# A change to a kernel

A Trainium2 kernel in raw Bass. Each change is traced through the code before it is run; then its result is given, and at the end why.

## The inputs

The reference program's inputs, by name, type and shape:

~~~text
x: float32 [16, 512, 512]
ctx_768: float32 [16, 512, 384]
L0_xattn_W_text: float32 [512, 512]
L0_xattn_b_text: float32 [512]
L0_xattn_W_audio: float32 [384, 512]
L0_xattn_b_audio: float32 [512]
L0_xattn_W_out: float32 [512, 512]
L0_xattn_b_out: float32 [512]
L0_xattn_g1: float32 [512]
L0_xattn_beta1: float32 [512]
L0_xattn_g2: float32 [512]
L0_xattn_beta2: float32 [512]
L0_xattn_g_out: float32 [512]
L0_xattn_beta_out: float32 [512]
~~~

## The kernel

This version passes the check below.

~~~python
import concourse.bass as bass
from concourse import mybir
from contextlib import ExitStack
def cross_attention(nc, x_rows, x_cols, ctx_rows, ctx_cols, w_text, b_text, b_text_col, w_audio, w_audio_t, b_audio, b_audio_col,
                    w_out, b_out, g1, beta1, g2, beta2, g_out, beta_out, out):
    f32 = mybir.dt.float32
    f32r = mybir.dt.float32r
    ALU = mybir.AluOpType
    ACT = mybir.ActivationFunctionType
    AX = mybir.AxisListType
    P = 128
    BATCHES, _, ROWS_H = x_rows.shape
    H = w_out.shape[1]
    D = w_audio.shape[0]
    T = ROWS_H // H
    L = T * P
    KH = H // P
    KD = D // P
    assert T == 4 and KH == 4 and L == 512
    SCALE = float(H) ** -0.5
    EPS = 1e-5
    DMA = 16
    def done(b, per_batch, i):
        return b * per_batch + (i + 1)
    ctx = ExitStack()
    with ctx:
        def sb(name, shape, dt=f32):
            return ctx.enter_context(nc.sbuf_tensor(name, shape, dt))
        def sem(name):
            return ctx.enter_context(nc.semaphore(name))
        wt_hi, wt_lo = sb("wt_hi", [P, KH, H], f32r), sb("wt_lo", [P, KH, H], f32r)
        wa_hi, wa_lo = sb("wa_hi", [P, KD, H], f32r), sb("wa_lo", [P, KD, H], f32r)
        wv_hi, wv_lo = sb("wv_hi", [P, KD, H], f32r), sb("wv_lo", [P, KD, H], f32r)
        res_row = sb("res_row", [P, H])
        go_row, be_row = sb("go_row", [P, H]), sb("be_row", [P, H])
        cols = sb("cols", [P, 6, KH])
        G1, BETA1, G2, BETA2, BA, BT = range(6)
        bias_cols = sb("bias_cols", [P, 2, KH])
        ident = sb("ident", [P, P])
        ones = sb("ones", [P, P], f32r)
        same_of_32 = sb("same_of_32", [P, P])
        consts = sb("consts", [P, 4, T])
        MINUS_HALF, EPSILON, ZERO, ONE = range(4)
        w_mean = sb("w_mean", [P, KD + KH + 2])
        xT_in, cT_in = sb("xT_in", [P, KH, L]), sb("cT_in", [P, KD, L])
        c_in = sb("c_in", [P, T, D])
        y = sb("y", [P, T, H])
        xT_hi, xT_lo = sb("xT_hi", [P, KH, L], f32r), sb("xT_lo", [P, KH, L], f32r)
        cT_hi, cT_lo = sb("cT_hi", [P, KD, L], f32r), sb("cT_lo", [P, KD, L], f32r)
        c_hi, c_lo = sb("c_hi", [P, T, D], f32r), sb("c_lo", [P, T, D], f32r)
        q_raw, k_raw = sb("q_raw", [P, KH, L]), sb("k_raw", [P, KH, L])
        work = sb("work", [P, T, L])
        squares = sb("squares", [P, KH, L])
        diag_hi, diag_lo = sb("diag_hi", [P, T, P], f32r), sb("diag_lo", [P, T, P], f32r)
        qT_hi, qT_lo = sb("qT_hi", [P, KH, L], f32r), sb("qT_lo", [P, KH, L], f32r)
        kT_hi, kT_lo = sb("kT_hi", [P, KH, L], f32r), sb("kT_lo", [P, KH, L], f32r)
        pT_hi, pT_lo = sb("pT_hi", [P, T, L], f32r), sb("pT_lo", [P, T, L], f32r)
        pcT_hi, pcT_lo = cT_hi, cT_lo
        s_max, s_bias = sb("s_max", [P, T]), sb("s_bias", [P, T])
        p_sum, p_inv = sb("p_sum", [P, T]), sb("p_inv", [P, T])
        y_bn, y_mv = sb("y_bn", [P, T, 6]), sb("y_mv", [P, T, 2])
        y_var, y_rstd = sb("y_var", [P, T]), sb("y_rstd", [P, T])
        y_mr, y_bias = sb("y_mr", [P, T]), sb("y_bias", [P, T])
        bank = [ctx.enter_context(nc.psum_tensor(f"bank{i}", [P, 512], f32)) for i in range(8)]
        A, B = bank[0:4], bank[4:8]
        wt_in, wa_in = q_raw, k_raw[:, 0:KD, :]
        wo_in, waT_in = work[:, :, :], c_in[:, :, :]
        ba_cols = y[:, :, 0:P]
        ba_row, bt_row = squares[:, 0, :], squares[:, 1, :]
        audio_squares0 = xT_in
        s_wt = [sem(f"wt_landed{c}") for c in range(KH)]
        s_wa = [sem(f"wa_landed{c}") for c in range(KD)]
        s_xT0 = [sem(f"xT_of_batch0_landed{c}") for c in range(KH)]
        s_cT0 = [sem(f"cT_of_batch0_landed{c}") for c in range(KD)]
        s_wo, s_waT = sem("wo_landed"), sem("waT_landed")
        s_brows, s_rows = sem("projection_bias_rows_landed"), sem("output_rows_landed")
        s_ones, s_same = sem("ones_made"), sem("same_of_32_made")
        s_cols = sem("cols_landed")
        s_const = sem("constants_made")
        s_ident0 = sem("identity_cleared")
        s_wmean = sem("weight_means")
        s_bcent = sem("biases_centred")
        s_wthi, s_wtlo = sem("wt_hi_made"), sem("wt_lo_made")
        s_wahi, s_walo = sem("wa_hi_made"), sem("wa_lo_made")
        s_bacols = sem("ba_cols_made")
        s_wvmm, s_resmm = sem("wv_product"), sem("res_product")
        s_wvhi, s_wvlo, s_res = sem("wv_hi_made"), sem("wv_lo_made"), sem("res_row_made")
        s_xTin, s_cTin, s_cin = sem("xT_landed"), sem("cT_landed"), sem("c_landed")
        s_xin = [sem(f"x_tile{t}_landed") for t in range(T)]
        s_xThi, s_xTlo = sem("xT_hi_made"), sem("xT_lo_made")
        s_cThi, s_cTlo = sem("cT_hi_made"), sem("cT_lo_made")
        s_chi, s_clo = sem("c_hi_made"), sem("c_lo_made")
        s_xres = sem("x_plus_res")
        class Side:
            def __init__(self, name, inT, in_hi, in_lo, w_hi, w_lo, chunks, raw, hi, lo, bias, g, beta):
                self.inT, self.in_hi, self.in_lo, self.w_hi, self.w_lo = inT, in_hi, in_lo, w_hi, w_lo
                self.chunks, self.raw, self.hi, self.lo = chunks, raw, hi, lo
                self.var, self.rstd = sb(name + "_var_eps", [P, T]), sb(name + "_rstd", [P, T])
                self.folded = sb(name + "_folded", [P, L // 32])
                self.rstd_hi, self.rstd_lo = sb(name + "_rstd_hi", [P, T], f32r), sb(name + "_rstd_lo", [P, T])
                self.bias, self.g, self.beta = bias, g, beta
                self.product_made = sem(name + "_product")
                self.biased = sem(name + "_biased")
                self.squared = sem(name + "_squared")
                self.added = sem(name + "_squares_added")
                self.fold_made = sem(name + "_fold_made")
                self.summed = sem(name + "_summed")
                self.var_made = sem(name + "_var_made")
                self.rstd_made = sem(name + "_rstd_made")
                self.rstd_hi_made, self.rstd_lo_made = sem(name + "_rstd_hi_made"), sem(name + "_rstd_lo_made")
                self.diag_made = sem(name + "_diag_made")
                self.spread = sem(name + "_rstd_spread")
                self.normed = sem(name + "_normed")
                self.affine = sem(name + "_affine")
                self.hi_made, self.lo_made = sem(name + "_hi"), sem(name + "_lo")
        audio = Side("audio", cT_in, cT_hi, cT_lo, wa_hi, wa_lo, KD, k_raw, kT_hi, kT_lo, 0, G2, BETA2)
        text = Side("text", xT_in, xT_hi, xT_lo, wt_hi, wt_lo, KH, q_raw, qT_hi, qT_lo, 1, G1, BETA1)
        s_smm, s_smax, s_sbias, s_exp = (
            sem("scores_product"), sem("scores_max"), sem("scores_bias"), sem("exp_made"))
        s_pinv = sem("p_inv_made")
        s_ptr, s_phi, s_plo = sem("pT_in_psum"), sem("pT_hi_made"), sem("pT_lo_made")
        s_pcmm, s_pchi, s_pclo = sem("p_ctx_product"), sem("pcT_hi_made"), sem("pcT_lo_made")
        s_omm, s_y, s_ybn, s_ymv = (
            sem("output_product"), sem("y_summed"), sem("y_bn_stats"), sem("y_mean_var"))
        s_yvar, s_yrs, s_ymr, s_ybias = sem("y_var_made"), sem("y_rstd_made"), sem("y_mr_made"), sem("y_bias_made")
        s_yn, s_yg, s_yout = sem("y_normed"), sem("y_scaled"), sem("y_finished")
        s_yg_last, s_yout_last = sem("last_y_scaled"), sem("last_y_finished")
        s_stored = [sem(f"out_tile{t}_stored") for t in range(T)]
        block = ctx.enter_context(nc.Block())
        @block.sync
        def _(sp):
            def load_xT(b):
                sp.dma_start(xT_in[:, :, :], x_cols[b, :, :]
                             .rearrange("p (c l) -> p c l", c=KH)).then_inc(s_xTin, DMA)
            def load_cT(b):
                sp.dma_start(cT_in[:, :, :], ctx_cols[b, :, :]
                             .rearrange("p (c l) -> p c l", c=KD)).then_inc(s_cTin, DMA)
            def load_c(b):
                sp.dma_start(c_in[:, :, :], ctx_rows[b, :, :]
                             .rearrange("p (t d) -> p t d", t=T)).then_inc(s_cin, DMA)
            def load_x(b, t):
                sp.dma_start(y[:, t, :], x_rows[b, :, t * H:(t + 1) * H]).then_inc(s_xin[t], DMA)
            def store(b, t):
                sp.dma_start(out[b, :, t * H:(t + 1) * H], y[:, t, :]).then_inc(s_stored[t], DMA)
            for inp, src, w, w_src, landed, w_landed, chunks in (
                    (xT_in, x_cols, wt_in, w_text, s_xT0, s_wt, KH),
                    (cT_in, ctx_cols, wa_in, w_audio, s_cT0, s_wa, KD)):
                for c in range(chunks):
                    sp.dma_start(w[:, c, :], w_src[c * P:(c + 1) * P, :]).then_inc(w_landed[c], DMA)
                    sp.dma_start(inp[:, c, :], src[0, :, c * L:(c + 1) * L]).then_inc(landed[c], DMA)
            sp.wait_ge(s_cTlo, KD)
            load_cT(1)
            sp.wait_ge(audio.fold_made, 2)
            load_xT(1)
            sp.wait_ge(s_wvmm, KD)
            load_c(0)
            sp.wait_ge(s_resmm, 1)
            for t in range(T):
                load_x(0, t)
            def step(b, next2=True):
                if next2:
                    sp.wait_ge(s_xTlo, done(b + 1, KH, KH - 1))
                    load_xT(b + 2)
                    sp.wait_ge(s_cTlo, done(b + 1, KD, KD - 1))
                    load_cT(b + 2)
                sp.wait_ge(s_clo, done(b, T, T - 1))
                load_c(b + 1)
                for t in range(T + 1):
                    if t < T:
                        sp.wait_ge(s_yout, done(b, T, t))
                        store(b, t)
                    if t:
                        sp.wait_ge(s_stored[t - 1], DMA * (b + 1))
                        load_x(b + 1, t - 1)
            def last_stores(b):
                for t in (1, 2, 3, 0):
                    if t:
                        sp.wait_ge(s_yout_last, t)
                    else:
                        sp.wait_ge(s_yout, done(b, T, 0))
                    store(b, t)
            step(0)
            with sp.Fori(1, BATCHES - 2) as b:
                step(b)
            step(BATCHES - 2, next2=False)
            last_stores(BATCHES - 1)
            for t in range(T):
                sp.wait_ge(s_stored[t], DMA * BATCHES)
        @block.tensor
        def _(pe):
            def product(psum, pairs, chunks, before_chunk=lambda k: None, after_chunk=lambda k: None):
                for k in range(chunks):
                    before_chunk(k)
                    for n, (l, r) in enumerate(pairs):
                        last = nc.tensor.matmul(psum, l(k), r(k), start=(k == 0 and n == 0),
                                                stop=(k == chunks - 1 and n == len(pairs) - 1))
                    if k < chunks - 1:
                        after_chunk(k)
                return last
            def halves(t, left_hi, left_lo, right_hi, right_lo):
                rows = slice(t * P, (t + 1) * P)
                lh, ll = (lambda k: left_hi[:, k, rows]), (lambda k: left_lo[:, k, rows])
                rh, rl = (lambda k: right_hi[:, k, :]), (lambda k: right_lo[:, k, :])
                return [(lh, rh), (lh, rl), (ll, rh)]
            def tile_product(t, left_hi, left_lo, right_hi, right_lo, chunks, psum, before_chunk=lambda k: None):
                return product(psum, halves(t, left_hi, left_lo, right_hi, right_lo), chunks, before_chunk)
            def project_as_cut(side, banks, in_hi_made, in_lo_made, w_hi_made, w_lo_made):
                for k in range(side.chunks):
                    for n in range(3):
                        if n == 0:
                            pe.wait_ge(in_hi_made, k + 1)
                            pe.wait_ge(w_hi_made, k + 1)
                        elif n == 1:
                            pe.wait_ge(in_lo_made, k + 1)
                            pe.wait_ge(w_lo_made, k + 1)
                        for c in range(KH):
                            l, r = halves(c, side.w_hi, side.w_lo, side.in_hi, side.in_lo)[n]
                            last = nc.tensor.matmul(banks[c][:, :], l(k), r(k), start=(k == 0 and n == 0),
                                                    stop=(k == side.chunks - 1 and n == 2))
                            if k == side.chunks - 1 and n == 2:
                                last.then_inc(side.product_made, 1)
            def project(side, c, after_chunk=lambda k: None):
                product(B[c][:, :], halves(c, side.w_hi, side.w_lo, side.in_hi, side.in_lo), side.chunks,
                        after_chunk=after_chunk).then_inc(side.product_made, 1)
            def project_audio(b, reused=True):
                pe.wait_ge(s_cTlo, done(b, KD, KD - 1))
                for c in range(KH):
                    if reused:
                        pe.wait_ge(s_y, done(b - 2, T, c))
                    elif c == 0:
                        pe.wait_ge(s_wvlo, KD)
                    project(audio, c)
            def project_text(b, c, after_chunk=lambda k: None):
                pe.wait_ge(s_xTlo, done(b, KH, KH - 1))
                pe.wait_ge(audio.biased, done(b, KH, c))
                project(text, c, after_chunk)
            def sum_partitions(side, b, bank, last_reader):
                pe.wait_ge(*last_reader)
                pe.wait_ge(side.fold_made, done(b, 2, 1))
                nc.tensor.matmul(bank[:, 0:L // 32], same_of_32[:, :], side.folded[:, :], start=True,
                                 stop=True).then_inc(side.summed, 1)
            def spread(side, b, bank):
                pe.wait_ge(side.diag_made, done(b, 2, 1))
                for diag in (diag_hi, diag_lo):
                    last = nc.tensor.matmul(bank[:, :], ones[:, :], diag[:, :, :].rearrange("p t i -> p (t i)"),
                                            start=(diag is diag_hi), stop=(diag is diag_lo))
                last.then_inc(side.spread, 1)
            def set_up_product(k, left, psum, ready):
                last = nc.tensor.matmul(psum, left, wo_in[:, k, :], start=(k == 0), stop=(k == KH - 1))
                if k == KH - 1:
                    last.then_inc(ready, 1)
            def first_scores():
                pe.wait_ge(s_res, 1)
                for k in range(KH):
                    pe.wait_ge(audio.lo_made, k + 1)
                    pe.wait_ge(text.lo_made, k + 1)
                    for t in range(T):
                        for n, (l, r) in enumerate(halves(t, qT_hi, qT_lo, kT_hi, kT_lo)):
                            last = nc.tensor.matmul(A[t][:, :], l(k), r(k), start=(k == 0 and n == 0),
                                                    stop=(k == KH - 1 and n == 2))
                        if k == KH - 1:
                            last.then_inc(s_smm, 1)
            def scores(b, after_tile=lambda t: None):
                pe.wait_ge(text.lo_made, done(b, KH, 0))
                def chunk(k):
                    pe.wait_ge(audio.lo_made, done(b, KH, k))
                    if k:
                        pe.wait_ge(text.lo_made, done(b, KH, k))
                for t in range(T):
                    tile_product(t, qT_hi, qT_lo, kT_hi, kT_lo, KH, A[t][:, :],
                                 chunk if t == 0 else lambda k: None).then_inc(s_smm, 1)
                    after_tile(t)
            def transpose_probs(b, t, j, bank):
                return nc.tensor.transpose(bank[:, t * P:(t + 1) * P], work[:, t, j * P:(j + 1) * P], ident[:, :])
            def probs_t(b):
                pe.wait_ge(s_exp, done(b, T, T - 1))
                for j in range(T):
                    for t in range(T):
                        last = transpose_probs(b, t, j, A[j])
                    last.then_inc(s_ptr, 1)
            def probs_t_of_tile(b, t):
                pe.wait_ge(s_y, done(b - 1, T, T - 1))
                pe.wait_ge(s_exp, done(b, T, t))
                for j in range(T):
                    last = transpose_probs(b, t, j, B[j])
                    if t == T - 1:
                        last.then_inc(s_ptr, 1)
            def probs_ctx(b, i, by_tile=False, after_chunk=lambda k: None):
                pe.wait_ge(s_clo, done(b, T, T - 1))
                def chunk(j):
                    if by_tile or j == 0:
                        pe.wait_ge(s_plo, done(b, T, j if by_tile else T - 1))
                d = slice(i * P, (i + 1) * P)
                ch, cl = (lambda j: c_hi[:, j, d]), (lambda j: c_lo[:, j, d])
                ph, pl = (lambda j: pT_hi[:, j, :]), (lambda j: pT_lo[:, j, :])
                product(A[i][:, :], [(ch, ph), (cl, ph), (ch, pl)], T, chunk, after_chunk).then_inc(s_pcmm, 1)
            def output(b, tiles, next1=True):
                def chunk(k):
                    pe.wait_ge(s_pclo, done(b, KD, k))
                for t in tiles:
                    if next1:
                        pe.wait_ge(text.biased, done(b + 1, KH, t))
                    else:
                        pe.wait_ge(s_plo, done(b, T, T - 1))
                    tile_product(t, pcT_hi, pcT_lo, wv_hi, wv_lo, KD, B[t][:, :],
                                 chunk if t == 0 else lambda k: None).then_inc(s_omm, 1)
            project_as_cut(text, B, s_xThi, s_xTlo, s_wthi, s_wtlo)
            project_as_cut(audio, A, s_cThi, s_cTlo, s_wahi, s_walo)
            pe.wait_ge(s_waT, DMA)
            pe.wait_ge(s_wo, DMA)
            for i in range(KD):
                pe.wait_ge(text.biased, i + 1)
                for k in range(KH):
                    set_up_product(k, waT_in[:, k, i * P:(i + 1) * P], B[i][:, :], s_wvmm)
                    if (i, k) == (0, 0):
                        sum_partitions(text, 0, B[3], (text.biased, KH))
                    elif (i, k) == (1, 0):
                        pe.wait_ge(s_ones, 1)
                        spread(text, 0, B[3])
                    elif (i, k) == (2, 0):
                        sum_partitions(audio, 0, A[3], (audio.biased, KH))
                    elif (i, k) == (2, 3):
                        spread(audio, 0, A[3])
            pe.wait_ge(s_bacols, 1)
            for k in range(KH):
                set_up_product(k, ba_cols[:, k, 0:P], A[0][:, :], s_resmm)
            pe.wait_ge(s_const, 5)
            def step(b, first=False):
                if first:
                    first_scores()
                else:
                    scores(b)
                project_audio(b + 1, reused=not first)
                probs_t(b)
                project_text(b + 1, 0)
                project_text(b + 1, 1)
                sum_partitions(audio, b + 1, A[3], (s_plo, done(b, T, T - 1)))
                project_text(b + 1, 2)
                project_text(b + 1, 3, lambda k: k == 0 and spread(audio, b + 1, A[3]))
                probs_ctx(b, 0)
                probs_ctx(b, 1, after_chunk=lambda k: k == 2 and sum_partitions(
                    text, b + 1, A[3], (audio.normed, done(b + 1, KH, KH - 1))))
                probs_ctx(b, 2)
                spread(text, b + 1, A[3])
                output(b, range(T))
            def last_step(b):
                scores(b, lambda t: t > 1 and probs_t_of_tile(b, t - 2))
                probs_t_of_tile(b, T - 2)
                probs_t_of_tile(b, T - 1)
                for i in range(KD):
                    probs_ctx(b, i, by_tile=True)
                output(b, range(T), next1=False)
            step(0, first=True)
            with pe.Fori(1, BATCHES - 1) as b:
                step(b)
            last_step(BATCHES - 1)
        @block.scalar
        def _(act):
            def cut_xT(b, chunks):
                if 0 in chunks:
                    act.wait_ge(s_xTin, DMA * b)
                for c in chunks:
                    nc.scalar.activation(xT_hi[:, c, :], xT_in[:, c, :], ACT.Copy).then_inc(s_xThi, 1)
            def cut_cT(b):
                act.wait_ge(s_cTin, DMA * b)
                for c in range(KD):
                    nc.scalar.activation(cT_hi[:, c, :], cT_in[:, c, :], ACT.Copy).then_inc(s_cThi, 1)
            def first_hi(side, c, w, w_hi, w_col, landed, hi_made, w_hi_made):
                act.wait_ge(landed[c], DMA)
                nc.scalar.activation(side.in_hi[:, c, :], side.inT[:, c, :], ACT.Copy).then_inc(hi_made, 1)
                act.wait_ge(s_wmean, 2 * (w_col + c) + 2)
                nc.scalar.activation(w_hi[:, c, :], w[:, c, :], ACT.Identity,
                                     bias=w_mean[:, w_col + c:w_col + c + 1]).then_inc(w_hi_made, 1)
            def cut_c(b):
                act.wait_ge(s_cin, DMA * (b + 1))
                for t in range(T):
                    nc.scalar.activation(c_hi[:, t, :], c_in[:, t, :], ACT.Copy).then_inc(s_chi, 1)
            def first_bias(side, c, banks):
                act.wait_ge(side.product_made, c + 1)
                nc.scalar.activation(side.raw[:, c, :], banks[c][:, :], ACT.Identity,
                                     bias=bias_cols[:, side.bias, c:c + 1]).then_inc(side.biased, 1)
            def first_square(side, c, squares):
                square(side, 0, (c,), squares, first=True)
            def square(side, b, chunks, squares=squares, first=False):
                if side is text and 0 in chunks and not first:
                    act.wait_ge(audio.fold_made, done(b, 2, 1))
                for c in chunks:
                    act.wait_ge(side.biased, done(b, KH, c))
                    nc.scalar.activation(squares[:, c, :], side.raw[:, c, :], ACT.Square).then_inc(side.squared, 1)
            def variance(side, b, bank):
                act.wait_ge(side.summed, done(b, 1, 0))
                for g in range(4):
                    group = slice(32 * g, 32 * g + 32)
                    nc.scalar.activation(side.var[group, :],
                                         bank[group, 0:L // 32].rearrange("p (t g) -> p g t", g=4)[:, g, :],
                                         ACT.Identity, scale=1.0 / H,
                                         bias=consts[group, EPSILON, 0:1]).then_inc(side.var_made, 1)
            def cut_rstd(side, b):
                act.wait_ge(side.rstd_made, done(b, 1, 0))
                nc.scalar.activation(side.rstd_hi[:, :], side.rstd[:, :], ACT.Copy).then_inc(side.rstd_hi_made, 1)
            def affine_chunk(side, b, c):
                act.wait_ge(side.normed, done(b, KH, c))
                nc.scalar.activation(side.raw[:, c, :], side.raw[:, c, :], ACT.Identity,
                                     scale=cols[:, side.g, c:c + 1],
                                     bias=cols[:, side.beta, c:c + 1]).then_inc(side.affine, 1)
            def cut_chunk(side, b, c):
                act.wait_ge(side.affine, done(b, KH, c))
                nc.scalar.activation(side.hi[:, c, :], side.raw[:, c, :], ACT.Copy).then_inc(side.hi_made, 1)
            def affine(side, b, chunks=range(KH + 1)):
                for c in chunks:
                    if c < KH:
                        affine_chunk(side, b, c)
                    if c:
                        cut_chunk(side, b, c - 1)
            def exps(b, tiles):
                for t in tiles:
                    act.wait_ge(s_sbias, done(b, T, t))
                    nc.scalar.activation(work[:, t, :], A[t][:, :], ACT.Exp, scale=SCALE,
                                         bias=s_bias[:, t:t + 1],
                                         accum_out=p_sum[:, t:t + 1]).then_inc(s_exp, 1)
            def probs_hi(b, banks):
                for j in range(T):
                    act.wait_ge(s_ptr, done(b, T, j))
                    nc.scalar.activation(pT_hi[:, j, :], banks[j][:, :], ACT.Copy).then_inc(s_phi, 1)
            def probs_ctx_hi(b, i):
                act.wait_ge(s_pcmm, done(b, KD, i))
                nc.scalar.activation(pcT_hi[:, i, :], A[i][:, :], ACT.Copy).then_inc(s_pchi, 1)
            def norm_y(b, tiles=range(T), by_tile=False):
                for t in tiles:
                    if by_tile or t == 0:
                        act.wait_ge(s_ybias, done(b, 1, t))
                    nc.scalar.activation(y[:, t, :], y[:, t, :], ACT.Identity, scale=y_rstd[:, t:t + 1],
                                         bias=y_bias[:, t:t + 1]).then_inc(s_yn, 1)
            def first_audio_hi(c):
                first_hi(audio, c, wa_in, wa_hi, KH + 2, s_cT0, s_cThi, s_wahi)
            for c in range(KH):
                first_hi(text, c, wt_in, wt_hi, 0, s_xT0, s_xThi, s_wthi)
            first_audio_hi(0)
            act.wait_ge(s_wtlo, KH)
            act.wait_ge(s_bcent, 2)
            first_bias(text, 0, B)
            first_bias(text, 1, B)
            first_square(text, 0, squares)
            first_audio_hi(1)
            first_bias(text, 2, B)
            first_square(text, 1, squares)
            first_bias(text, 3, B)
            first_audio_hi(2)
            first_square(text, 2, squares)
            first_square(text, 3, squares)
            act.wait_ge(s_walo, KD)
            act.wait_ge(s_xTlo, KH)
            act.wait_ge(s_const, 4)
            first_bias(audio, 0, A)
            first_bias(audio, 1, A)
            variance(text, 0, B[3])
            first_square(audio, 0, audio_squares0)
            first_bias(audio, 2, A)
            cut_rstd(text, 0)
            first_square(audio, 1, audio_squares0)
            first_bias(audio, 3, A)
            first_square(audio, 2, audio_squares0)
            first_square(audio, 3, audio_squares0)
            affine_chunk(text, 0, 0)
            affine_chunk(text, 0, 1)
            cut_chunk(text, 0, 0)
            variance(audio, 0, A[3])
            affine_chunk(text, 0, 2)
            cut_rstd(audio, 0)
            cut_chunk(text, 0, 1)
            affine_chunk(text, 0, 3)
            cut_chunk(text, 0, 2)
            affine_chunk(audio, 0, 0)
            cut_chunk(audio, 0, 0)
            cut_chunk(text, 0, 3)
            for c in range(1, KH):
                affine_chunk(audio, 0, c)
                cut_chunk(audio, 0, c)
            for i in range(KD):
                act.wait_ge(s_wvmm, i + 1)
                nc.scalar.activation(wv_hi[:, i, :], B[i][:, :], ACT.Copy).then_inc(s_wvhi, 1)
            cut_xT(1, range(KH))
            def step(b, first=False, next1=True, next2=True):
                if next1:
                    if not first:
                        act.wait_ge(s_omm, done(b - 1, T, T - 1))
                    cut_cT(b + 1)
                if not next1:
                    cut_c(b)
                exps(b, (0,) if next1 else (0, 1))
                if not first:
                    norm_y(b - 1, (0, 1))
                exps(b, (1,) if next1 else (2,))
                if not first:
                    norm_y(b - 1, (2, 3))
                exps(b, (2, 3) if next1 else (3,))
                if not next1:
                    probs_hi(b, B)
                if next1:
                    cut_c(b)
                    square(audio, b + 1, range(KH))
                    probs_hi(b, A)
                    variance(audio, b + 1, A[3])
                    square(text, b + 1, (0,))
                    cut_rstd(audio, b + 1)
                    square(text, b + 1, (1, 2))
                    affine(audio, b + 1, (0, 1))
                    square(text, b + 1, (3,))
                    affine(audio, b + 1, (2, 3, 4))
                probs_ctx_hi(b, 0)
                if next1:
                    variance(text, b + 1, A[3])
                probs_ctx_hi(b, 1)
                if next1:
                    cut_rstd(text, b + 1)
                probs_ctx_hi(b, 2)
                if next1:
                    affine(text, b + 1)
                if next2:
                    cut_xT(b + 2, range(KH))
            step(0, first=True)
            with act.Fori(1, BATCHES - 2) as b:
                step(b)
            step(BATCHES - 2, next2=False)
            step(BATCHES - 1, next1=False, next2=False)
            norm_y(BATCHES - 1, by_tile=True)
        @block.vector
        def _(dve):
            def f(ap):
                return ap.bitcast(f32)
            def row_mean(row, col, landed, landed_at):
                dve.wait_ge(landed, landed_at)
                nc.vector.reduce_sum(w_mean[:, col:col + 1], row, AX.X).then_inc(s_wmean, 1)
                dve.wait_ge(s_wmean, 2 * col + 1)
                nc.vector.tensor_scalar(w_mean[:, col:col + 1], w_mean[:, col:col + 1], -1.0 / H, None,
                                        ALU.mult).then_inc(s_wmean, 1)
            def first_lo(side, w, w_col, w_landed, hi_made, lo_made, w_hi_made, w_lo_made):
                for c in range(side.chunks):
                    col = w_col + c
                    row_mean(w[:, c, :], col, w_landed[c], DMA)
                    dve.wait_ge(hi_made, c + 1)
                    nc.vector.tensor_tensor(side.in_lo[:, c, :], side.inT[:, c, :], f(side.in_hi[:, c, :]),
                                            ALU.subtract).then_inc(lo_made, 1)
                    dve.wait_ge(w_hi_made, c + 1)
                    nc.vector.scalar_tensor_tensor(out=side.w_lo[:, c, :], in0=w[:, c, :],
                                                   scalar=w_mean[:, col:col + 1],
                                                   in1=f(side.w_hi[:, c, :]), op0=ALU.add,
                                                   op1=ALU.subtract).then_inc(w_lo_made, 1)
            def centre_bias(side, row, column, col):
                row_mean(row, col, s_brows, 2 * DMA)
                dve.wait_ge(s_wmean, 2 * col + 2)
                nc.vector.tensor_scalar(bias_cols[:, side.bias, :], cols[:, column, :], w_mean[:, col:col + 1], None,
                                        ALU.add).then_inc(s_bcent, 1)
            def cut_xT(b, chunks):
                for c in chunks:
                    dve.wait_ge(s_xThi, done(b, KH, c))
                    nc.vector.tensor_tensor(xT_lo[:, c, :], xT_in[:, c, :], f(xT_hi[:, c, :]),
                                            ALU.subtract).then_inc(s_xTlo, 1)
            def cut_cT(b):
                for c in range(KD):
                    dve.wait_ge(s_cThi, done(b, KD, c))
                    nc.vector.tensor_tensor(cT_lo[:, c, :], cT_in[:, c, :], f(cT_hi[:, c, :]),
                                            ALU.subtract).then_inc(s_cTlo, 1)
            def cut_c(b, t):
                dve.wait_ge(s_chi, done(b, T, t))
                nc.vector.tensor_tensor(c_lo[:, t, :], c_in[:, t, :], f(c_hi[:, t, :]),
                                        ALU.subtract).then_inc(s_clo, 1)
            def add_bias(side, b, chunks, banks=B):
                for c in chunks:
                    dve.wait_ge(side.product_made, done(b, KH, c))
                    nc.vector.tensor_scalar(side.raw[:, c, :], banks[c][:, :],
                                            bias_cols[:, side.bias, c:c + 1], None,
                                            ALU.add).then_inc(side.biased, 1)
            def add_audio_squares0():
                for c in range(1, KH):
                    dve.wait_ge(audio.squared, c + 1)
                    if c > 1:
                        dve.wait_ge(audio.added, c - 1)
                    nc.vector.tensor_tensor(audio_squares0[:, 0, :], audio_squares0[:, 0, :], audio_squares0[:, c, :],
                                            ALU.add).then_inc(audio.added, 1)
            def fold(side, b, squares=squares):
                u32 = mybir.dt.uint32
                dve.wait_ge(side.added, done(b, KH - 1, KH - 2))
                nc.vector.transpose(squares[:, 1, :].bitcast(u32), squares[:, 0, :].bitcast(u32)).then_inc(side.fold_made, 1)
                dve.wait_ge(side.fold_made, done(b, 2, 0))
                nc.vector.reduce_sum(side.folded[:, :], squares[:, 1, :].rearrange("p (n i) -> p n i", i=32),
                                     AX.X).then_inc(side.fold_made, 1)
            def diagonals(side, b):
                for diag, column, made in ((diag_hi, side.rstd, side.rstd_made), (diag_lo, side.rstd_lo, side.rstd_lo_made)):
                    dve.wait_ge(made, done(b, 1, 0))
                    nc.vector.tensor_tensor(diag[:, :, :],
                                            ident[:, :].rearrange("p (o i) -> p o i", o=1).broadcast_to([P, T, P]),
                                            column[:, :].rearrange("p (t o) -> p t o", o=1).broadcast_to([P, T, P]),
                                            ALU.mult).then_inc(side.diag_made, 1)
            def norm(side, b, c, bank=A[3]):
                if c == 0:
                    dve.wait_ge(side.spread, done(b, 1, 0))
                nc.vector.tensor_tensor(side.raw[:, c, :], side.raw[:, c, :], bank[:, :],
                                        ALU.mult).then_inc(side.normed, 1)
            def cut(side, b, c):
                dve.wait_ge(side.hi_made, done(b, KH, c))
                nc.vector.tensor_tensor(side.lo[:, c, :], side.raw[:, c, :], f(side.hi[:, c, :]),
                                        ALU.subtract).then_inc(side.lo_made, 1)
            def score_max(b, t):
                dve.wait_ge(s_smm, done(b, T, t))
                nc.vector.reduce_max(s_max[:, t:t + 1], A[t][:, :], AX.X).then_inc(s_smax, 1)
                dve.wait_ge(s_smax, done(b, T, t))
                nc.vector.tensor_scalar(s_bias[:, t:t + 1], s_max[:, t:t + 1], -SCALE, None,
                                        ALU.mult).then_inc(s_sbias, 1)
            def inverse_sums(b):
                dve.wait_ge(s_exp, done(b, T, T - 1))
                nc.vector.reciprocal(p_inv[:, :], p_sum[:, :]).then_inc(s_pinv, 1)
            def probs_lo(b, banks):
                for j in range(T):
                    dve.wait_ge(s_phi, done(b, T, j))
                    nc.vector.tensor_tensor(pT_lo[:, j, :], banks[j][:, :], f(pT_hi[:, j, :]),
                                            ALU.subtract).then_inc(s_plo, 1)
            def probs_ctx_lo(b, i):
                dve.wait_ge(s_pchi, done(b, KD, i))
                nc.vector.tensor_tensor(pcT_lo[:, i, :], A[i][:, :], f(pcT_hi[:, i, :]),
                                        ALU.subtract).then_inc(s_pclo, 1)
            def scale_and_shift(b, t):
                dve.wait_ge(s_yn, done(b, T, t))
                nc.vector.tensor_tensor(y[:, t, :], y[:, t, :], go_row[:, :], ALU.mult).then_inc(s_yg_last, 1)
                dve.wait_ge(s_yg_last, t)
                nc.vector.tensor_tensor(y[:, t, :], y[:, t, :], be_row[:, :], ALU.add).then_inc(s_yout_last, 1)
            def output_rows(b, t):
                if t == 0:
                    dve.wait_ge(s_pinv, done(b, 1, 0))
                dve.wait_ge(s_xres, done(b, T, t))
                dve.wait_ge(s_omm, done(b, T, t))
                nc.vector.scalar_tensor_tensor(out=y[:, t, :], in0=B[t][:, :], scalar=p_inv[:, t:t + 1],
                                               in1=y[:, t, :], op0=ALU.mult, op1=ALU.add).then_inc(s_y, 1)
                dve.wait_ge(s_y, done(b, T, t))
                nc.vector.bn_stats(y_bn[:, t, :], y[:, t, :]).then_inc(s_ybn, 1)
                dve.wait_ge(s_walo, 1)
                dve.wait_ge(s_ybn, done(b, T, t))
                nc.vector.bn_aggr(y_mv[:, t, :], y_bn[:, t, :]).then_inc(s_ymv, 1)
            dve.wait_ge(s_const, 4)
            nc.vector.tensor_copy(ones[:, :], consts[:, ONE, 0:1].broadcast_to([P, P])).then_inc(s_ones, 1)
            dve.wait_ge(s_const, 5)
            same = same_of_32[:, :].rearrange("p (g i) -> p g i", i=32)
            nc.vector.reduce_sum(same[:, 0, :], ident[:, :].rearrange("p (g i) -> p i g", i=32),
                                 AX.X).then_inc(s_same, 1)
            dve.wait_ge(s_same, 1)
            nc.vector.tensor_copy(same[:, 1:4, :], same[:, 0:1, :].broadcast_to([P, 3, 32])).then_inc(s_same, 1)
            dve.wait_ge(s_same, 2)
            first_lo(text, wt_in, 0, s_wt, s_xThi, s_xTlo, s_wthi, s_wtlo)
            dve.wait_ge(s_cols, 6 * DMA)
            centre_bias(text, bt_row, BT, KH)
            centre_bias(audio, ba_row, BA, KH + 1)
            nc.vector.tensor_copy(ba_cols, cols[:, BA, :].rearrange("p (c o) -> p c o", o=1)
                                  .broadcast_to([P, KH, P])).then_inc(s_bacols, 1)
            first_lo(audio, wa_in, KH + 2, s_wa, s_cThi, s_cTlo, s_wahi, s_walo)
            fold(text, 0)
            diagonals(text, 0)
            norm(text, 0, 0, B[3])
            norm(text, 0, 1, B[3])
            add_audio_squares0()
            fold(audio, 0, audio_squares0)
            norm(text, 0, 2, B[3])
            norm(text, 0, 3, B[3])
            diagonals(audio, 0)
            norm(audio, 0, 0)
            norm(audio, 0, 1)
            cut(audio, 0, 0)
            norm(audio, 0, 2)
            cut(audio, 0, 1)
            norm(audio, 0, 3)
            dve.wait_ge(s_rows, 3 * DMA)
            dve.wait_ge(s_resmm, 1)
            nc.vector.tensor_tensor(res_row[:, :], A[0][:, :], res_row[:, :], ALU.add).then_inc(s_res, 1)
            cut(audio, 0, 2)
            cut(audio, 0, 3)
            for i in range(KD):
                dve.wait_ge(s_wvhi, i + 1)
                nc.vector.tensor_tensor(wv_lo[:, i, :], B[i][:, :], f(wv_hi[:, i, :]),
                                        ALU.subtract).then_inc(s_wvlo, 1)
            cut_xT(1, range(KH))
            def step(b, first=False, next1=True):
                if first:
                    cut_cT(b + 1)
                score_max(b, 0)
                if next1 and not first:
                    cut_cT(b + 1)
                    cut_xT(b + 1, (0, 1))
                score_max(b, 1)
                if next1 and not first:
                    cut_xT(b + 1, (2, 3))
                elif not next1:
                    for t in range(T):
                        cut_c(b, t)
                score_max(b, 2)
                score_max(b, 3)
                inverse_sums(b)
                if next1:
                    for t in range(T):
                        add_bias(audio, b + 1, (t,))
                        cut_c(b, t)
                else:
                    probs_lo(b, B)
                if next1:
                    probs_lo(b, A)
                if next1:
                    add_bias(text, b + 1, (0,))
                    fold(audio, b + 1)
                    add_bias(text, b + 1, (1,))
                    diagonals(audio, b + 1)
                    add_bias(text, b + 1, (2,))
                    norm(audio, b + 1, 0)
                    norm(audio, b + 1, 1)
                    norm(audio, b + 1, 2)
                    add_bias(text, b + 1, (3,))
                    norm(audio, b + 1, 3)
                    cut(audio, b + 1, 0)
                    fold(text, b + 1)
                    for c in range(1, KH):
                        cut(audio, b + 1, c)
                probs_ctx_lo(b, 0)
                if next1:
                    diagonals(text, b + 1)
                probs_ctx_lo(b, 1)
                probs_ctx_lo(b, 2)
                if next1:
                    for c in range(KH):
                        norm(text, b + 1, c)
                    cut(text, b + 1, 0)
                    output_rows(b, 0)
                    cut(text, b + 1, 1)
                    cut(text, b + 1, 2)
                    output_rows(b, 1)
                    cut(text, b + 1, 3)
                    output_rows(b, 2)
                    output_rows(b, 3)
                else:
                    output_rows(b, 0)
                    for t in range(1, T):
                        output_rows(b, t)
                    for t in range(1, T):
                        scale_and_shift(b, t)
            step(0, first=True)
            with dve.Fori(1, BATCHES - 1) as b:
                step(b)
            step(BATCHES - 1, next1=False)
        @block.gpsimd
        def _(pool):
            nc.gpsimd.memset(ident[:, :], 0.0).then_inc(s_ident0, 1)
            for const, value in ((MINUS_HALF, -0.5), (EPSILON, EPS), (ZERO, 0.0), (ONE, 1.0)):
                nc.gpsimd.memset(consts[:, const, :], value).then_inc(s_const, 1)
            pool.wait_ge(s_ident0, 1)
            nc.gpsimd.affine_select(out=ident[:, :], in_=ident[:, :], compare_op=ALU.not_equal, fill=1.0,
                                    base=0, pattern=[[-1, P]], channel_multiplier=1).then_inc(s_const, 1)
            for row, v in ((ba_row, b_audio), (bt_row, b_text)):
                pool.dma_start(row, v.rearrange("(a h) -> a h", a=1).partition_broadcast(P)).then_inc(s_brows, DMA)
            for i, v in enumerate((g1, beta1, g2, beta2, b_audio_col, b_text_col)):
                pool.dma_start(cols[:, i, :], v).then_inc(s_cols, DMA)
            pool.dma_start(waT_in, w_audio_t.rearrange("(c p) d -> p c d", p=P)).then_inc(s_waT, DMA)
            pool.dma_start(wo_in, w_out.rearrange("(c p) h -> p c h", p=P)).then_inc(s_wo, DMA)
            for row, v in ((res_row, b_out), (go_row, g_out), (be_row, beta_out)):
                pool.dma_start(row[:, :], v.rearrange("(a h) -> a h", a=1).partition_broadcast(P)).then_inc(s_rows, DMA)
            def add_squares(side, b):
                for c in range(1, KH):
                    pool.wait_ge(side.squared, done(b, KH, c))
                    if c > 1:
                        pool.wait_ge(side.added, done(b, KH - 1, c - 2))
                    nc.gpsimd.tensor_tensor(squares[:, 0, :], squares[:, 0, :], squares[:, c, :],
                                            ALU.add).then_inc(side.added, 1)
            def inverse_deviation(side, b):
                pool.wait_ge(side.var_made, done(b, 4, 3))
                nc.gpsimd.tensor_tensor(side.rstd[:, :], side.var[:, :], consts[:, MINUS_HALF, :],
                                        ALU.pow).then_inc(side.rstd_made, 1)
                pool.wait_ge(side.rstd_hi_made, done(b, 1, 0))
                nc.gpsimd.tensor_tensor(side.rstd_lo[:, :], side.rstd[:, :], side.rstd_hi[:, :].bitcast(f32),
                                        ALU.subtract).then_inc(side.rstd_lo_made, 1)
            def add_residual(b):
                for t in range(T):
                    pool.wait_ge(s_xin[t], DMA * (b + 1))
                    nc.gpsimd.tensor_tensor(y[:, t, :], y[:, t, :], res_row[:, :], ALU.add).then_inc(s_xres, 1)
            def norms(b, n, t):
                nc.gpsimd.tensor_tensor(y_var[:, t], y_mv[:, t, 1], consts[:, EPSILON, t], ALU.add).then_inc(s_yvar, 1)
                pool.wait_ge(s_yvar, done(b, 1, n))
                nc.gpsimd.tensor_tensor(y_rstd[:, t], y_var[:, t], consts[:, MINUS_HALF, t],
                                        ALU.pow).then_inc(s_yrs, 1)
                pool.wait_ge(s_yrs, done(b, 1, n))
                nc.gpsimd.tensor_tensor(y_mr[:, t], y_mv[:, t, 0], y_rstd[:, t], ALU.mult).then_inc(s_ymr, 1)
                pool.wait_ge(s_ymr, done(b, 1, n))
                nc.gpsimd.tensor_tensor(y_bias[:, t], consts[:, ZERO, t], y_mr[:, t],
                                        ALU.subtract).then_inc(s_ybias, 1)
            def scale_and_shift(b, t):
                pool.wait_ge(s_yn, done(b, T, t))
                nc.gpsimd.tensor_tensor(y[:, t, :], y[:, t, :], go_row[:, :], ALU.mult).then_inc(s_yg, 1)
                pool.wait_ge(s_yg, done(b, T, t))
                nc.gpsimd.tensor_tensor(y[:, t, :], y[:, t, :], be_row[:, :], ALU.add).then_inc(s_yout, 1)
            def finish(b):
                pool.wait_ge(s_ymv, done(b, T, T - 1))
                norms(b, 0, slice(0, T))
                for t in range(T):
                    scale_and_shift(b, t)
            def finish_last(b):
                for t in range(T):
                    pool.wait_ge(s_ymv, done(b, T, t))
                    norms(b, t, slice(t, t + 1))
                scale_and_shift(b, 0)
            pool.wait_ge(s_const, 5)
            add_squares(text, 0)
            inverse_deviation(text, 0)
            for c in range(KH):
                if c == 1:
                    inverse_deviation(audio, 0)
                pool.wait_ge(text.hi_made, c + 1)
                nc.gpsimd.tensor_tensor(qT_lo[:, c, :], q_raw[:, c, :], qT_hi[:, c, :].bitcast(f32),
                                        ALU.subtract).then_inc(text.lo_made, 1)
            pool.wait_ge(s_res, 1)
            def step(b, first=False, next1=True):
                if not first:
                    finish(b - 1)
                if next1:
                    add_squares(audio, b + 1)
                    inverse_deviation(audio, b + 1)
                    add_squares(text, b + 1)
                    inverse_deviation(text, b + 1)
                add_residual(b)
            step(0, first=True)
            with pool.Fori(1, BATCHES - 1) as b:
                step(b)
            step(BATCHES - 1, next1=False)
            finish_last(BATCHES - 1)
def kernel(**inputs):
    import numpy as _np
    import concourse.bacc as _bacc
    from concourse import mybir as _mybir
    from concourse.bass_utils import run_bass_kernel_spmd as _run
    P = 128
    x = _np.asarray(inputs["x"])
    c = _np.asarray(inputs["ctx_768"])
    def rows(a):
        n, r, d = a.shape
        return a.reshape(n, P, (r // P) * d)
    def columns(a):
        n, r, d = a.shape
        return a.reshape(n, P, r // P, d // P, P).transpose(0, 4, 3, 2, 1).reshape(n, P, (d // P) * r)
    def column(v):
        return v.reshape(-1, P).T
    w = {k.removeprefix("L0_xattn_"): _np.asarray(v) for k, v in inputs.items()}
    given = {
        "x_rows": rows(x), "x_cols": columns(x), "ctx_rows": rows(c), "ctx_cols": columns(c),
        "w_text": w["W_text"], "b_text": w["b_text"], "w_audio": w["W_audio"], "w_audio_t": w["W_audio"].T,
        "b_audio": w["b_audio"], "w_out": w["W_out"], "b_out": w["b_out"],
        "g1": column(w["g1"]), "beta1": column(w["beta1"]), "g2": column(w["g2"]), "beta2": column(w["beta2"]),
        "b_audio_col": column(w["b_audio"]), "b_text_col": column(w["b_text"]),
        "g_out": w["g_out"], "beta_out": w["beta_out"],
    }
    nc = _bacc.Bacc("TRN2", target_bir_lowering=False, num_devices=1)
    arrays, aps = {}, {}
    for name, a in given.items():
        a = _np.ascontiguousarray(a)
        arrays[f"in_{name}"] = a
        aps[name] = nc.dram_tensor(f"in_{name}", a.shape, _mybir.dt.from_np(a.dtype), kind="ExternalInput").ap()
    n, r, d = x.shape
    aps["out"] = nc.dram_tensor("out_rows", (n, P, (r // P) * d), _mybir.dt.float32, kind="ExternalOutput").ap()
    cross_attention(nc, **aps)
    res = _run(nc, [arrays], core_ids=[0])
    return res.results[0]["out_rows"].reshape(n, r, d)
~~~

## The check

Each version is built for the chip and then run in the instruction-level simulator with its race detector on. The run must end, and the outputs must be finite and agree with the reference within bounds. A version can fail by a data race, a semaphore race, a deadlock, NaN or inf, wrong values, a read of memory that it has not written, or a refusal by the build. The simulator fills memory that was never written with NaN and refuses most reads of bytes that still belong to an earlier tile. The race detector takes semaphore waits and drains, with what follows from them, as order. Queue order serves between TensorE's matmuls and transposes, except in the row-tile case below; on another engine it does not order a compute instruction's write after an earlier compute instruction's read, whatever the distance. It also counts as data races, when nothing orders them, two engines on one PSUM bank and 32-partition quadrant, reads included; two matmuls from different row tiles of one tiling mode into one bank and quadrant; and two Pool instructions in which different Q7 cores both read or both write the same 16 partitions, the cores being counted from each operand's start partition. A wait on an engine's compute instruction covers its earlier compute instructions. Most reads of SBUF or PSUM bytes last written under another tensor's name are refused, padding included.

## Change 1, to the kernel above

~~~diff
--- before.py
+++ after.py
@@ -250,16 +250,25 @@
                 if k == KH - 1:
                     last.then_inc(ready, 1)
             def first_scores():
-                pe.wait_ge(s_res, 1)
+                def tile(t, k):
+                    for n, (l, r) in enumerate(halves(t, qT_hi, qT_lo, kT_hi, kT_lo)):
+                        last = nc.tensor.matmul(A[t][:, :], l(k), r(k), start=(k == 0 and n == 0),
+                                                stop=(k == KH - 1 and n == 2))
+                    if k == KH - 1:
+                        last.then_inc(s_smm, 1)
                 for k in range(KH):
                     pe.wait_ge(audio.lo_made, k + 1)
                     pe.wait_ge(text.lo_made, k + 1)
-                    for t in range(T):
-                        for n, (l, r) in enumerate(halves(t, qT_hi, qT_lo, kT_hi, kT_lo)):
-                            last = nc.tensor.matmul(A[t][:, :], l(k), r(k), start=(k == 0 and n == 0),
-                                                    stop=(k == KH - 1 and n == 2))
-                        if k == KH - 1:
-                            last.then_inc(s_smm, 1)
+                    tile(1, k)
+                    tile(2, k)
+                    if k == 0:
+                        pe.wait_ge(s_res, 1)
+                    tile(0, k)
+                    if k == 1:
+                        pe.wait_ge(audio.normed, KH)
+                        tile(T - 1, 0)
+                    if k:
+                        tile(T - 1, k)
             def scores(b, after_tile=lambda t: None):
                 pe.wait_ge(text.lo_made, done(b, KH, 0))
                 def chunk(k):
@@ -461,21 +470,24 @@
             first_bias(audio, 3, A)
             first_square(audio, 2, audio_squares0)
             first_square(audio, 3, audio_squares0)
+            variance(audio, 0, A[3])
             affine_chunk(text, 0, 0)
             affine_chunk(text, 0, 1)
+            cut_rstd(audio, 0)
             cut_chunk(text, 0, 0)
-            variance(audio, 0, A[3])
+            cut_chunk(text, 0, 1)
             affine_chunk(text, 0, 2)
-            cut_rstd(audio, 0)
-            cut_chunk(text, 0, 1)
-            affine_chunk(text, 0, 3)
-            cut_chunk(text, 0, 2)
             affine_chunk(audio, 0, 0)
             cut_chunk(audio, 0, 0)
+            affine_chunk(audio, 0, 1)
+            cut_chunk(audio, 0, 1)
+            cut_chunk(text, 0, 2)
+            affine_chunk(audio, 0, 2)
+            cut_chunk(audio, 0, 2)
+            affine_chunk(text, 0, 3)
             cut_chunk(text, 0, 3)
-            for c in range(1, KH):
-                affine_chunk(audio, 0, c)
-                cut_chunk(audio, 0, c)
+            affine_chunk(audio, 0, 3)
+            cut_chunk(audio, 0, 3)
             for i in range(KD):
                 act.wait_ge(s_wvmm, i + 1)
                 nc.scalar.activation(wv_hi[:, i, :], B[i][:, :], ACT.Copy).then_inc(s_wvhi, 1)
@@ -654,22 +666,22 @@
             first_lo(audio, wa_in, KH + 2, s_wa, s_cThi, s_cTlo, s_wahi, s_walo)
             fold(text, 0)
             diagonals(text, 0)
+            add_audio_squares0()
+            fold(audio, 0, audio_squares0)
             norm(text, 0, 0, B[3])
             norm(text, 0, 1, B[3])
-            add_audio_squares0()
-            fold(audio, 0, audio_squares0)
             norm(text, 0, 2, B[3])
+            diagonals(audio, 0)
             norm(text, 0, 3, B[3])
-            diagonals(audio, 0)
             norm(audio, 0, 0)
             norm(audio, 0, 1)
             cut(audio, 0, 0)
             norm(audio, 0, 2)
-            cut(audio, 0, 1)
-            norm(audio, 0, 3)
             dve.wait_ge(s_rows, 3 * DMA)
             dve.wait_ge(s_resmm, 1)
             nc.vector.tensor_tensor(res_row[:, :], A[0][:, :], res_row[:, :], ALU.add).then_inc(s_res, 1)
+            cut(audio, 0, 1)
+            norm(audio, 0, 3)
             cut(audio, 0, 2)
             cut(audio, 0, 3)
             for i in range(KD):
@@ -804,9 +816,8 @@
             pool.wait_ge(s_const, 5)
             add_squares(text, 0)
             inverse_deviation(text, 0)
+            inverse_deviation(audio, 0)
             for c in range(KH):
-                if c == 1:
-                    inverse_deviation(audio, 0)
                 pool.wait_ge(text.hi_made, c + 1)
                 nc.gpsimd.tensor_tensor(qT_lo[:, c, :], q_raw[:, c, :], qT_hi[:, c, :].bitcast(f32),
                                         ALU.subtract).then_inc(text.lo_made, 1)
~~~

### Trace

1. Hunks in order.
- PE `first_scores`: the single `s_res` wait moves inside k=0. Tiles run 1, 2, 0, 3 instead of 0..3, tile 3 is deferred to k=1 behind `audio.normed >= 4`, and banks A[0..3] and `s_smm` are touched.
- ACT setup: audio `variance` and `cut_rstd` move earlier, and the text and audio affine and cut chunks are reinterleaved.
- DVE setup: the audio squares and fold come before the text norms, `diagonals(audio, 0)` comes before text norm 3, and the `res_row` add comes before `cut(audio, 0, 1)` and `norm(audio, 0, 3)`.
- Pool setup: `inverse_deviation(audio, 0)` runs before the `qT_lo` loop.

2. Are A[1] and A[2] free when tiles 1 and 2 write them before the `s_res` wait? Their last readers are `first_bias(audio, 1, A)` and `first_bias(audio, 2, A)` on ACT. PE has already passed `sum_partitions(audio, 0, A[3], (audio.biased, KH))`, which waits for `audio.biased >= 4`. Both banks are free.

3. Is A[0] free? The residual product goes there, and DVE reads it in the `res_row` add, which increments `s_res`. `tile(0, 0)` stands after `pe.wait_ge(s_res, 1)`, so that read is over.

4. Is A[3] free? The old `s_res` wait covered all four audio norms, because they stood before the add on DVE. Now norm 3 stands after it, so `s_res` no longer covers it. The new `pe.wait_ge(audio.normed, KH)` sits before `tile(T - 1, 0)` at k=1, and count 4 is norm 3's own completion. ACT's variance read of A[3] precedes `cut_rstd`, then the diagonals, then PE's own audio spread. A[3] is free.

5. Accumulation of tile 3: at k=1 come chunk 0 with start, then chunk 1, and afterwards chunks 2 and 3 in the loop. Each chunk appears once. Chunk 0 operands were covered by the k=0 waits. Each tile keeps its own bank, so no start flag clears another group.

6. Can the setup stall? Follow the audio chain.
- DVE `add_audio_squares0` needs `audio.squared` 2, 3, 4. ACT issues those squares before the moved `variance`, so they arrive.
- `fold(audio, 0, audio_squares0)` gives `audio.fold_made` 2. PE's `sum_partitions(audio)` follows `spread(text)`, whose diagonals DVE finished earlier.
- `audio.summed` 1 frees ACT's four variance operations. Pool then computes `rstd` and waits for `rstd_hi_made`.
- ACT reaches `cut_rstd(audio, 0)` after text affine 0 and 1. These need `text.normed` 1 and 2, which DVE issues right after the fold.
- DVE's `diagonals(audio, 0)` follows text norm 2 and needs Pool's `rstd_lo_made`, which depends only on that ACT cut.
There is no cycle up to this point.

7. Do the new diagonals overwrite `diag_hi` while PE still reads it for text? DVE's `norm(text, 0, 0, B[3])` waited for `text.spread >= 1`, the last matmul of that spread, so the reads are over. PE's audio spread then waits for `audio.diag_made >= 2`.

8. Remaining chains.
- ACT text affine 2 needs `text.normed` 3, before DVE's diagonals. Audio affine 0, 1, 2 need `audio.normed` 1, 2, 3. Between them DVE waits for `audio.hi_made` 1, which ACT produces after audio affine 0.
- DVE's `s_resmm` comes from PE before `first_scores`; its `s_bacols` was made earlier on DVE. Then `cut(audio, 0, 1)` needs `hi_made` 2, which ACT makes after norm 1.
- Norm 3 then runs and lets ACT's audio affine 3 and PE's k=1 wait pass.
- Pool's loop needs `text.hi_made` 1..4, which ACT supplies in order: cuts 0, 1, 2, 3, each after its affine.
No deadlock appears. The write of `audio_squares0` (that is, `xT_in`) by the next load is still gated by `audio.fold_made >= 2`.

9. What does `s_smm` now mean at k=3? In the last trip the calls are `tile(1, 3)`, `tile(2, 3)`, `tile(0, 3)`, `tile(3, 3)`, each ending in `last.then_inc(s_smm, 1)`. The values are therefore 1 when A[1] is done, 2 when A[2] is done, 3 when A[0] is done and 4 when A[3] is done. Before the change they were 1 for A[0], 2 for A[1], 3 for A[2] and 4 for A[3].

10. The consumer was not altered. `score_max(b, t)` has `dve.wait_ge(s_smm, done(b, T, t))` and then `reduce_max(s_max[:, t:t + 1], A[t][:, :], AX.X)`. For b=0, t=0 the threshold is 1, and the read is of A[0]. At value 1 PE has finished only `tile(1, 3)`. Six matmuls, those of `tile(2, 3)` and `tile(0, 3)`, remain until A[0] is complete, and three of them write A[0].

11. Could another DVE wait before that read cover `tile(0, 3)`? The instructions in front are `wv_lo` (`s_wvhi`), `cut_xT(1)` (`s_xThi`) and `cut_cT(1)` (`s_cThi`). ACT makes these from `s_wvmm` and from DMA loads gated on `s_cTlo` and `audio.fold_made`. None depends on a score matmul. PE increments nothing between `tile(1, 3)` and `tile(0, 3)` on which DVE waits, other than `s_smm` itself. Nothing orders the read against the three writes.

12. The other thresholds: t=1 waits for 2 and A[1] was done at 1; t=2 waits for 3 and A[2] was done at 2; t=3 waits for 4 and A[3] is done at 4. All three are covered. `exps(0, (0,))` on ACT waits only for `s_sbias` 1, which follows the early maximum, so ACT's read of A[0] is exposed as well. From batch 1 on, `scores` keeps the order 0..3.

13. A single engine raises `s_smm`, in order, so the wait is met by one known increment. The fault lies in the bank, not in the semaphore's own ordering. The Trainium skill's page "PSUM — Partial Sum Buffer" says a TensorE write and a VectorE read of one bank and quadrant at once raise a collision, so unordered access is a hazard even before values are considered. An early maximum could also leave poor values, but that is secondary to the unordered pair.

14. Forecast: every static order except one holds. The unprotected pair is PE's `tile(0, 3)` writing A[0] and DVE's `score_max(0, 0)` reading A[0] at `s_smm >= 1`. The race detector should report it as a data race on that PSUM bank, ahead of any comparison of values.

Verdict before the run: it fails with a data race (chance of passing: 3 in 100).

### Result

The version failed with a data race.

~~~text
PsumBankConflict: PSUM bank conflict (core 0): DVE READ(bank0) and the earlier PE WRITE(bank0) both use PSUM bank 0, partitions 0-31, and nothing orders them: the earlier instruction is PE instruction #151 and engine DVE is only synchronized with PE instructions through #145.
Prior Instruction I-430 :  PE Matmult out=[dt.float32@bank0_set:[[512, 128], [1, 512]]] in=[dt.float32r@kT_hi_set+1536:[[2048, 128], [1, 512]], dt.float32r@qT_lo_set+1536:[[2048, 128], [1, 128]]] start_tensor_calc=False stop_tensor_calc=True tile_size=(128, 128) tile_position=(0, 0)  update:S[scores_product]++1
Current Instruction I-1806 : DVE TensorReduce wait:S[scores_product]>=1 out=[dt.float32@s_max_set:[[4, 128], [1, 1]]] in=[dt.float32@bank0_set:[[512, 128], [1, 512]]] op=AluOpType.max axis=AxisListType.X  update:S[scores_max]++1
~~~

## Trying a fix

Steps 9, 10 and 14 found this fault. The message's PE #145 ends `tile(1, 3)`, which supplies `scores_product` 1; I-430, #151, ends `tile(0, 3)` on bank 0, which DVE's I-1806 reads. Repair: finish tile 0 first, keeping the late `s_res` wait.

~~~diff
--- before.py
+++ after.py
@@ -260,9 +260,11 @@
                     pe.wait_ge(audio.lo_made, k + 1)
                     pe.wait_ge(text.lo_made, k + 1)
+                    if k:
+                        tile(0, k)
                     tile(1, k)
                     tile(2, k)
                     if k == 0:
                         pe.wait_ge(s_res, 1)
-                    tile(0, k)
+                        tile(0, 0)
                     if k == 1:
                         pe.wait_ge(audio.normed, KH)
~~~

At k=3 the tiles now finish 0, 1, 2, 3, so each `score_max(0, t)` waits for its own bank. At k=0, `tile(0, 0)` still follows the `s_res` wait, and each chunk still appears once, with its start flag first. No wait or count is added. The remaining risk is a second fault in the reordered setup; its chains show no cycle and no uncovered bank. Chance of passing: 93 in 100.

The patched version passed the check.

The pass confirms that the count order at k=3 and the late `s_res` wait fit together; the patched version was not run on a chip. The patch cures the fault. It gives up the change's order 1, 2, 0 at k=1 and k=2 too, where nothing is incremented; only k=3 needed it. The other hunks ran together, so none is proven alone.

## Why change 1 failed

The rule comes from the code and the message: a count covers only what PE issued up to its increment, while `score_max(b, t)` takes the value `done(b, T, t)`, which is t+1 in batch 0, to mean that A[t] is complete. Before the change, `for t in range(T)` kept the two in step.

A chip would be exposed too. The Trainium skill's PSUM page says that a TensorE write and a VectorE read of one bank and quadrant at once raise `PSUM_COLLISION` and can return wrong data. The read could also see A[0] without its last chunk.

The trace in hindsight. The forecast was right, and steps 9 and 10 decided it.

Step 14 is false in "every static order except one holds". ACT's `exps(0, (0,))` waits only for `s_sbias` 1 and also reads A[0] unordered with `tile(0, 3)`, as step 12 had said, so two reads are exposed. The patched version orders both.

Its pass, with the other moves kept, settles the questions of steps 4 to 8 for the simulator: the deferred tile 3, the reused diagonals and the setup chains.

To carry over. When a change reorders the producers that share one counting semaphore, list which buffer is complete at each count and compare it with the buffer that each consumer reads at that threshold. Only the order in the trip that increments matters for this, here k=3.
